# A change to a kernel

A Trainium2 kernel in raw Bass. Each change is traced through the code before it is run; then its result is given, and at the end why.

## The inputs

From the reference program:

~~~python
kernel_name = 'mk_adj_ffn_d2_adj_r2_7bce83'
~~~

The reference program's inputs, by name, type and shape:

~~~text
x: float32 [128, 64, 256]
adj: float32 [128, 64, 64]
nodemask: float32 [128, 64]
L0_gnn_Wqk: float32 [256, 512]
L0_gnn_Wv: float32 [256, 256]
L0_ffn_wg: float32 [256, 8]
L0_ffn_bg: float32 [8]
L0_ffn_w1: float32 [8, 256, 512]
L0_ffn_w3: float32 [8, 256, 512]
L0_ffn_w2: float32 [8, 512, 256]
L1_gnn_W1: float32 [256, 256]
L1_gnn_b1: float32 [256]
L1_gnn_W2: float32 [256, 256]
L1_gnn_b2: float32 [256]
L1_gnn_W3: float32 [256, 256]
L1_gnn_b3: float32 [256]
L1_ffn_Wg: float32 [256, 16]
L1_ffn_bg: float32 [16]
L1_ffn_We: float32 [16, 256, 256]
L1_ffn_be: float32 [16, 256]
~~~

## The kernel

This version passes the check below. Parts that the changes do not touch are left out, as marked.

~~~python
from contextlib import ExitStack
import concourse.bass as bass
from concourse import mybir
from concourse.bass import IndirectOffsetOnAxis, ds
F32 = mybir.dt.float32
F32R = mybir.dt.float32r
I32 = mybir.dt.int32
U32 = mybir.dt.uint32
ALU = mybir.AluOpType
ACT = mybir.ActivationFunctionType
AX = mybir.AxisListType
P = 128
GRAPHS, NODES, D = 128, 64, 256
TOKENS = GRAPHS * NODES
TILES = TOKENS // P
GT = 4
GROUPS = TILES // GT
KD = D // P
E0, F0 = 8, 512
KF = F0 // P
E1 = 16
CHUNK_G = (3, 4, 6, 3)
CHUNKS = len(CHUNK_G)
CHUNK_T = tuple(GT * n for n in CHUNK_G)
CHUNK_T0 = tuple(sum(CHUNK_T[0:i]) for i in range(CHUNKS))
HT = max(CHUNK_T)
FIRST = 2
FG = sum(CHUNK_G[0:FIRST])
XS = 7
REGION_T = TILES + 1
MOST_PAD = E0 * (P - 1) // P
FI = 2 * GT * FG - MOST_PAD
ITEMS = 2 * TILES + MOST_PAD
PART_ITEMS = (FI, ITEMS - FI)
ROWS = (E0 * REGION_T + MOST_PAD) * P
V0 = D + 2 * E0
WEIGHTS = 2 * KD * F0 + KF * D
LOADS = 2 * E0
EPS = 1e-5
JITTER2 = 2.0 * 0.01
ATT_SCALE = 1.0 / float(D) ** 0.5
CONST = {}
_at = 0
for _name, _n in (("ident", P), ("ones", P), ("eps", GT), ("minus_half", GT), ("minus_one", GT),
                  ("before", P), ("half_of", P), ("own_tile", GT),
# ... lines 46 to 50 left out
CONST_COLS = _at
CONST_FIRST = CONST["before"][1]
def wait(eng, sem, value):
    if isinstance(value, int) and value <= 0:
        return
    eng.wait_ge(sem, value)
class At:
    def __init__(self, h, parity, shift=0):
        self.n = 2 * h + parity + shift
        self.slot = (parity + shift) % 2
        self.used = h + (parity + shift) // 2
class At4:
    def __init__(self, h, quarter, shift=0):
        self.n = 4 * h + quarter + shift
        self.slot, self.used = (quarter + shift) % 2, 2 * h + (quarter + shift) // 2
        self.x_slot = (quarter + shift) % 4
def straight4(first, last, body):
    for k in range(first, last):
        body(k // 4, k % 4)
def straight(first, last, body):
    for k in range(first, last):
        body(k // 2, k % 2)
def looped(eng, first, last, body):
    with eng.Fori(first // 2, last // 2, 1) as h:
        body(h, 0)
        body(h, 1)
def program(nc, x, adjT, maskT, wqkT, wv, wvT, wg0, bg0, w1, w3, w2, gw, gb, wg1, bg1, we, be, const, out):
    ctx = ExitStack()
    with ctx:
        def sb(name, shape, dt=F32):
            return ctx.enter_context(nc.sbuf_tensor(name, shape, dt))
        def sem(name):
            return ctx.enter_context(nc.semaphore(name))
        def dram(name, rows):
            return nc.dram_tensor(name, [rows, D], F32, kind="Internal").ap()
# ... lines 86 to 106 left out
        def const_of(name, rows=P):
            n, at = CONST[name]
            return cst[0:rows, at:at + n]
        ident = const_of("ident")
        class Carve:
            def __init__(self, at):
                self.at = at
            def __call__(self, n, pattern=None, **sizes):
                part = work[:, self.at:self.at + n]
                self.at += n
                return part.rearrange(pattern, **sizes) if pattern else part
# ... lines 118 to 209 left out
        bank = [ctx.enter_context(nc.psum_tensor(f"bank{i}", [P, 512], F32)) for i in range(5)]
        bank56 = ctx.enter_context(nc.psum_tensor("bank56", [P, 2, 512], F32))
        bank += [bank56[:, 0], bank56[:, 1]]
        bank.append(ctx.enter_context(nc.psum_tensor("bank7", [P, 512], F32)))
        z_bank, v_bank = (bank[2], bank[3]), (bank[4], bank[1])
        RANKS = 160
# ... lines 216 to 329 left out
        EARLY, CONSTS = 1, 10
        SPLIT = 4
        SCATTER_FROM = 7
        UNITS = (3, 3, 3, 3, 4, 4, 4, 4, 0)
        TILES_BEFORE_LOAD = (9, 6, 7, 6, 4, 4)
        ROUTE_AT = (4, 8, 14)
        GATE_STEPS, EXP_AFTER = 10, 3
        blk = ctx.enter_context(nc.Block())
        def tokens4(t, g):
            return t[ds(g * (GT * P), GT * P), :].rearrange("(j p) n -> p j n", p=P)
# ... lines 340 to 357 left out
        def _(sp):
            def load(dst, src, done):
                sp.dma_start(dst, src).then_inc(done, 16)
            def by_k(w):
                return w.rearrange("(k p) n -> p k n", p=P)
            def load_x(g):
                if g >= XS:
                    sp.wait_ge(x1_n1_out[g % XS], 32 * (g // XS))
                sp.dma_start(x_sb[:, g % XS], tokens4(x, g)).then_inc(xin_in[g % XS], 16)
            def load_adj(slot, n, sem_in):
                for b in range(2):
                    rows = slice(b * NODES, (b + 1) * NODES)
                    sp.dma_start(adj_sb[rows, slot, :, rows],
                                 adjT[ds(n * (GT * 2), GT * 2), :, :]
                                 .rearrange("(j b) p n -> b p j n", b=2)[b]).then_inc(sem_in, 16)
            def load_adj_a(g):
                wait(sp, agg_mm, GT * (g - 1))
                load_adj(g % 2, g, adj_in[g % 2])
            def store_x1(g):
                sp.wait_ge(x1_done, g + 1)
                sp.dma_start(tokens4(x1_dram, g), x_sb[:, g % XS]).then_inc(x1_n1_out[g % XS], 16)
            def store_n1(g):
                sp.wait_ge(n1_done, g + 1)
                sp.dma_start(tokens4(n1_dram, g), x_sb[:, g % XS]).then_inc(x1_n1_out[g % XS], 16)
# ... lines 382 to 415 left out
            def rows_of(i):
                return ds(sp.value_load(row_of[0:1, ds(i.n, 1)], min_val=0, max_val=ROWS - P), P)
            def load_rows(i):
                wait(sp, xsT_mm, i.n - 1)
                sp.dma_start(xs[:, i.slot], xs_dram[rows_of(i), :]).then_inc(xs_in[i.slot], 16)
            def store_rows(i):
                sp.wait_ge(y_ready, i.n + 1)
                sp.dma_start(ys_dram[ds(i.n * P, P), :], y_sb[:, i.slot]).then_inc(ys_out[i.slot], 16)
            def stage_f(h, par):
                load_rows(At(h, par))
                store_rows(At(h, par, -4))
            def all_scattered(groups):
                for s in range(2):
                    sp.wait_ge(scattered[s], ((groups + 1 - s) // 2) * GT * 2 * 16)
            def pad(experts):
                for e in experts:
                    row = sp.value_load(pad_i[0:1, e:e + 1], min_val=0, max_val=ROWS - P)
                    sp.dma_start(xs_dram[ds(row, P), :], zero[:, :]).then_inc(rows_zeroed, 16)
            def load_c(g):
                wait(sp, half_sum, g.n)
                sp.dma_start(x1_sb[:, :, :], tokens4(x1_dram, g.n)).then_inc(x1_in, 16)
            def load_adj_c(g):
                wait(sp, a_mm[2], 2 * (g.n - 1))
                load_adj(g.slot, g.n, adjc_in[g.slot])
# ... lines 440 to 456 left out
            for g in range(GROUPS - XS, GROUPS):
                sp.wait_ge(x1_n1_out[g % XS], 32 * (g // XS + 1))
            load_c(At4(0, 0))
            for par in range(2):
                load_adj_c(At4(0, par))
            looped(sp, FI + 5, ITEMS - 1, stage_f)
            straight(ITEMS - 1, ITEMS, stage_f)
            straight(ITEMS, ITEMS + 4, lambda h, par: store_rows(At(h, par, -4)))
            def store_out(g):
                sp.wait_ge(out_done, g.n + 1)
                sp.dma_start(tokens4(out, g.n), outc[:, g.slot]).then_inc(out_out[g.slot], 16)
            def load_we(g):
                load_experts(sp, g, (0, 1), sp_held)
            def stage_c(nxt2, nxt, prev, prev2):
                def body(h, par):
                    if nxt:
                        load_adj_c(At4(h, par, 1))
                    if nxt2:
                        load_c(At4(h, par, 2))
                    if prev:
                        load_we(At4(h, par, -1))
                    if prev2:
                        store_out(At4(h, par, -2))
                return body
            load_c(At4(0, 1))
            straight4(0, 1, stage_c(True, False, False, False))
            straight4(1, 2, stage_c(True, True, True, False))
            straight4(2, 4, stage_c(True, True, True, True))
            straight4(4, 12, stage_c(True, True, True, True))
            straight4(12, GROUPS - 2, stage_c(True, True, True, True))
            straight4(GROUPS - 2, GROUPS - 1, stage_c(False, True, True, True))
            straight4(GROUPS - 1, GROUPS, stage_c(False, False, True, True))
            last, prior = At4(GROUPS // 4, 0, -1), At4(GROUPS // 4, 0, -2)
            load_experts(sp, last, (0,), sp_held)
            store_out(prior)
            for pair in range(2):
                sp.wait_ge(out_done, GROUPS + pair)
# ... lines 494 to 500 left out
        def _(pool):
# ... lines 502 to 505 left out
            def rsqrt(n, at, mv, mv_sem, ve, ve_sem, rstd, pow_sem, shift, rstd_sem):
                tiles = slice(at, at + GT)
                pool.wait_ge(mv_sem, n + 1)
                pool.tensor_tensor(ve[:, tiles], mv[:, tiles, 1], const_of("eps"), ALU.add).then_inc(ve_sem, 1)
                pool.wait_ge(ve_sem, 2 * n + 1)
                pool.tensor_tensor(rstd[:, tiles], ve[:, tiles], const_of("minus_half"), ALU.pow).then_inc(pow_sem, 1)
                pool.wait_ge(pow_sem, n + 1)
                pool.tensor_tensor(shift[:, tiles], mv[:, tiles, 0], rstd[:, tiles], ALU.mult).then_inc(ve_sem, 1)
                pool.wait_ge(ve_sem, 2 * (n + 1))
                pool.tensor_tensor(shift[:, tiles], shift[:, tiles], const_of("minus_one"), ALU.mult
                                   ).then_inc(rstd_sem, 1)
            def rsqrt_x(g):
                rsqrt(g, GT * g, mv1, mv1_done, ve1, ve1_done, rstd1, pow1_done, shift1, rstd1_done)
            def rsqrt_x1(g):
                rsqrt(g, GT * g, mv2, mv2_done, ve2, ve2_done, rstd2, pow2_done, shift2, rstd2_done)
            def load_for_scatter(q):
                wait(pool, scattered[q % 2], 2 * GT * 16 * (q // 2))
                pool.wait_ge(x1_n1_out[q % XS], 32 * (q // XS + 1))
                pool.dma_start(xg[:, q % 2], tokens4(n1_dram, q)).then_inc(xg_in[q % 2], 16)
# ... lines 525 to 537 left out
            def matrix(w, e):
                src = (w1, w3, w2)[w]
                return src[ds(e, 1), :, :].rearrange("e (k p) n -> p (e k) n", p=P)
            def as_rows(part, w):
                return part.rearrange("p (k n) -> p k n", n=(F0, F0, D)[w])
            def load_raw(e):
                for w in range(3):
                    pool.dma_start(as_rows(w_raw[w], w), matrix(w, e)).then_inc(raw_in[w], 16)
            def in_ring(t, w, slot):
                at = slot * WEIGHTS + w * KD * F0
                return t[:, at:at + KD * F0]
            def load_hi(e, slot):
                for w in range(3):
                    pool.dma_start(as_rows(in_ring(w_hi, w, slot), w), matrix(w, e)).then_inc(hi_in[w], 16)
# ... lines 552 to 579 left out
                if g in (0, 3):
                    load_raw(g // 3)
                    load_hi(g // 3, g // 3)
                if g == 6:
                    load_raw(2)
                    load_for_scatter(0)
                    load_for_scatter(1)
                now = UNITS[g - SCATTER_FROM] if g >= SCATTER_FROM else 0
                for u in range(now):
                    if unit == 0:
                        rsqrt_x(g + 2)
                        pool.wait_ge(routed, 1)
                    elif unit == CHUNK_T0[1]:
                        rsqrt_x(g + 2)
                        pool.wait_ge(routed, 2)
                    elif u == 2 and unit > CHUNK_T0[1] + 2 and g + 2 < GROUPS:
                        rsqrt_x(g + 2)
                    elif u == 2 and 2 < unit < CHUNK_T0[1]:
                        rsqrt_x(g + 2)
                    scatter(unit // GT, unit % GT)
                    unit += 1
                if not now and g + 2 < GROUPS:
                    rsqrt_x(g + 2)
            for unit in range(unit, GT * FG):
                scatter(unit // GT, unit % GT)
            rsqrt_x1(GROUPS - 2)
            rsqrt_x1(GROUPS - 1)
            unit = GT * FG
            pool.wait_ge(routed, 3)
            for q, tiles in zip(range(2, E0), TILES_BEFORE_LOAD):
                for unit in range(unit, unit + tiles):
                    if unit == CHUNK_T0[3]:
                        pool.wait_ge(routed, 4)
                    scatter(unit // GT, unit % GT)
                unit += 1 if tiles else 0
                prepare(q, q, q % 2)
            assert unit > CHUNK_T0[3]
            for unit in range(unit, TILES):
                scatter(unit // GT, unit % GT)
            for q in (E0, E0 + 1):
                prepare(q, q - E0, q % 2)
            def gather_slots(g):
                wait(pool, x2_done, g.n - 1)
                pool.wait_ge(slots_copied, GROUPS + g.n)
                pool.sem_inc(pool_held, 1)
                pool.tensor_copy(slot_now[:, g.slot],
                                 y_slot[:, ds(g.n * GT, GT), :].rearrange("p j c -> p (j c)")
                                 ).then_inc(slots_copied, 1)
                pool.wait_ge(slots_copied, GROUPS + g.n + 1)
                pool.sem_inc(pool_held, 1)
            def gather_rows(g, tiles):
                for j in tiles:
                    for c in range(2):
                        at = slot_now[:, g.slot, 2 * j + c:2 * j + c + 1].bitcast(U32)
                        pool.indirect_dma_start(yg[:, g.slot, j, c], None, ys_dram,
                                                IndirectOffsetOnAxis(ap=at, axis=0)).then_inc(yg_in[g.slot], 16)
            def gather_y(g):
                gather_slots(g)
                gather_rows(g, range(GT))
            def norm2(g):
                rsqrt(g.n, 0, mv1, mv3_done, ve1, ve3_done, rstd1, pow3_done, shift1, rstd3_done)
            def stage_c(nxt2, nxt, cur):
                def body(h, par):
                    if nxt2:
                        gather_y(At4(h, par, 2))
                    if nxt:
                        norm2(At4(h, par, 1))
                    if cur:
                        rsqrt(At4(h, par).n, 0, mv2, mv4_done, ve2, ve4_done, rstd2, pow4_done, shift2, rstd4_done)
                return body
            with pool.Fori(E0 // 2 + 1, E0 - 1, 1) as h:
                prepare(2 * h, 2 * h - E0, 0)
                prepare(2 * h + 1, 2 * h + 1 - E0, 1)
            prepare(LOADS - 2, E0 - 2, 0)
            prepare(LOADS - 1, E0 - 1, 1, more=False)
            pool.wait_ge(w_ready, LOADS)
            pool.wait_ge(y_placed, 1)
            for s in range(2):
                pool.wait_ge(scattered[s], 2 * GT * 16 * GROUPS // 2)
            last = [pool.value_load(out_of[0:1, s:s + 1], min_val=16, max_val=16 * ITEMS) for s in range(2)]
            for s in range(2):
                pool.wait_ge(ys_out[s], last[s])
                pool.sem_inc(pool_held, 1)
            gather_y(At4(0, 0))
            gather_slots(At4(0, 1))
            gather_rows(At4(0, 1), range(0, 2))
            norm2(At4(0, 0))
            gather_rows(At4(0, 1), range(2, GT))
            straight4(0, 4, stage_c(True, True, True))
            straight4(4, 12, stage_c(True, True, True))
            straight4(12, GROUPS - 2, stage_c(True, True, True))
            straight4(GROUPS - 2, GROUPS - 1, stage_c(False, True, True))
            straight4(GROUPS - 1, GROUPS, stage_c(False, False, True))
        @blk.scalar
        def _(act):
            def copy_mp():
                for b in range(KD):
                    act.wait_ge(mp_mm, b + 1)
                    act.activation(zvw[:, b, 0:D], bank[2 + b][:, 0:D], ACT.Copy).then_inc(mp_ready, 1)
            def copy_xnT(i):
                act.wait_ge(xnT_mm, i + 1)
                wait(act, agg_mm, 2 * i - 2)
                at = 2 * (i % 2)
                act.activation(xnT[:, at:at + 2].rearrange("p j k n -> p (j k n)"), bank[0][:, :], ACT.Copy
                               ).then_inc(xnT_ready, 1)
            def copy_zv(t):
                act.wait_ge(zg_mm, t + 1)
                act.activation(z_sb[:, t % GT], z_bank[t % 2][:, 0:D], ACT.Copy, scale=mask[:, t:t + 1]
                               ).then_inc(z_ready, 1)
                act.activation(xv_wg[:, t], z_bank[t % 2][:, D:V0], ACT.Copy).then_inc(xv_ready, 1)
                act.wait_ge(v_mm, t + 1)
                wait(act, x1_done, t // GT - 1)
                act.activation(v_sb[:, t // GT % 2, t % GT], v_bank[t % 2][:, 0:D], ACT.Copy
                               ).then_inc(v_ready, 1)
            def norm_tile(dst, src, rstd, shift, t):
                return act.activation(dst, src, ACT.Identity, scale=rstd[:, t:t + 1], bias=shift[:, t:t + 1])
            def norm_x(g, half):
                act.wait_ge(rstd1_done, g + 1)
                wait(act, w_dot, GT * (g - 1))
                for j in (2 * half, 2 * half + 1):
                    norm_tile(xn[:, g % 2, j], x_sb[:, g % XS, j], rstd1, shift1, GT * g + j).then_inc(xn_done, 1)
            def norm_x1(g):
                act.wait_ge(rstd2_done, g + 1)
                act.wait_ge(x1_n1_out[g % XS], 32 * (g // XS) + 16)
                for j in range(GT):
                    x1 = x_sb[:, g % XS, j]
                    ins = norm_tile(x1, x1, rstd2, shift2, GT * g + j)
                ins.then_inc(n1_done, 1)
            def exp_w(g):
                act.wait_ge(w_sub_done, g + 1)
                wait(act, w_rcp_done, g)
                for b in range(2):
                    act.activation(w_exp[:, b], bank[7][0:GT, b * NODES:(b + 1) * NODES], ACT.Exp, bias=w_neg[:, b:b + 1],
                                   accum_out=w_sum[:, b:b + 1]).then_inc(w_exp_done, 1)
            def prob(g):
                act.wait_ge(w_rcp_done, g + 1)
                wait(act, p_mm, g)
                for b in range(2):
                    act.activation(w_prob[:, b], w_exp[:, b], ACT.Copy, scale=w_rcp[:, b:b + 1]).then_inc(w_prob_done, 1)
            def route_exp_of(part, k):
                act.wait_ge(route_exp, 6 * part + 2 * k + 1)
                tiles = CHUNK_T[part]
                act.activation(r_b[:, 0:tiles, :], r_a[:, 0:tiles, :], ACT.Exp).then_inc(route_exp, 1)
# ... lines 723 to 751 left out
            def gelu(i):
                act.wait_ge(w1_mm, i.n + 1)
                wait(act, h_done, i.n - 1)
                act.activation(g_sb[:, i.slot], bank[2 + i.slot][:, :], ACT.Gelu).then_inc(gelu_done, 1)
            def hi_h(i):
                act.wait_ge(hsT_mm, i.n + 1)
                wait(act, y_mm, i.n)
                act.activation(hsT_hi[:, i.slot], bank[0][:, :], ACT.Copy).then_inc(hsT_hi_ready, 1)
            def hi_x(i):
                act.wait_ge(xsT_mm, i.n + 1)
                wait(act, w3_mm, i.n - 1)
                act.activation(xsT_hi[:, i.slot], bank[1][:, 0:D], ACT.Copy).then_inc(xsT_hi_ready, 1)
            def stage_f(first, second, third):
                def body(h, par):
                    if third:
                        hi_h(At(h, par, -2))
                    if first:
                        hi_x(At(h, par))
                    if second:
                        gelu(At(h, par, -1))
                return body
# ... lines 773 to 775 left out
            norm_x1(GROUPS - 2)
            straight(0, 1, stage_f(True, False, False))
            norm_x1(GROUPS - 1)
            straight(1, 2, stage_f(True, True, False))
            straight(2, 6, stage_f(True, True, True))
            route_exp_of(3, 0)
# ... lines 782 to 787 left out
            straight(ITEMS - 1, ITEMS, stage_f(True, True, True))
            straight(ITEMS, ITEMS + 1, stage_f(False, True, True))
            straight(ITEMS + 1, ITEMS + 2, stage_f(False, False, True))
            def norm_rows(dst, src, rstd, shift):
                return [act.activation(dst[:, j], src[:, j], ACT.Identity, scale=rstd[:, j:j + 1],
                                       bias=shift[:, j:j + 1]) for j in range(GT)]
            def norm_x2(g):
                act.wait_ge(rstd3_done, g.n + 1)
                wait(act, a_mm[0], 2 * (g.n - 1))
                norm_rows(n2[:, g.slot], x23[:, g.x_slot], rstd1, shift1)[-1].then_inc(n2_done, 1)
            def norm_x3(g, pair):
                act.wait_ge(rstd4_done, g.n + 1)
                wait(act, n3T_mm, 2 * g.n)
                for j in (2 * pair, 2 * pair + 1):
                    act.activation(n3[:, j], x23[:, g.x_slot, j], ACT.Identity, scale=rstd2[:, j:j + 1],
                                   bias=shift2[:, j:j + 1]).then_inc(n3_done, 1)
            norm_x2(At4(0, 0))
            for s in range(2):
                act.wait_ge(scattered[s], 2 * GT * 16 * GROUPS // 2)
            def copy_a(g, layer, pair):
                act.wait_ge(a_mm[layer], 2 * g.n + pair + 1)
                act.activation(hT[:, 2 * pair:2 * pair + 2].rearrange("p j k n -> p (j k n)"),
                               bank[pair][:, :], ACT.Copy).then_inc(a_ready[layer], 1)
            def relu(g, layer, pair):
                act.wait_ge(b_added[layer], 2 * g.n + pair + 1)
                act.activation(hrelu[:, 2 * pair:2 * pair + 2], hsum[:, 2 * pair:2 * pair + 2],
                               ACT.Relu).then_inc(relu_done[layer], 1)
            def copy_n3T(g, pair):
                act.wait_ge(n3T_mm, 2 * g.n + pair + 1)
                wait(act, out_mm, 2 * (g.n - 2) + pair + 1)
                wait(act, m_done, g.n - 1)
                act.activation(n3T[:, g.slot, 2 * pair:2 * pair + 2].rearrange("p j k n -> p (j k n)"),
                               bank[4 + pair][:, :], ACT.Copy).then_inc(n3T_ready, 1)
            def exp_lg(g):
                act.wait_ge(gate_step, GATE_STEPS * g.n + EXP_AFTER)
                act.activation(lg_e[:, :], lg_k[:, :], ACT.Exp, accum_out=lg_s[:, 2:3]).then_inc(lg_exp, 1)
            def stage_c(nxt, cur, prev):
                def body(h, par):
                    g, gp = At4(h, par), At4(h, par, -1)
                    if cur:
                        copy_a(g, 0, 0)
                        copy_a(g, 0, 1)
                        relu(g, 0, 0)
                        relu(g, 0, 1)
                        copy_a(g, 1, 0)
                        copy_a(g, 1, 1)
                    if prev:
                        norm_x3(gp, 0)
                    if cur:
                        relu(g, 1, 0)
                    if prev:
                        norm_x3(gp, 1)
                    if cur:
                        relu(g, 1, 1)
                    if prev:
                        copy_n3T(gp, 0)
                        copy_n3T(gp, 1)
                    if cur:
                        copy_a(g, 2, 0)
                        copy_a(g, 2, 1)
                    if nxt:
                        norm_x2(At4(h, par, 1))
                    if prev:
                        exp_lg(gp)
                return body
            act.wait_ge(w_ready, LOADS)
            straight4(0, 1, stage_c(True, True, False))
            straight4(1, 4, stage_c(True, True, True))
            straight4(4, 12, stage_c(True, True, True))
            straight4(12, GROUPS - 1, stage_c(True, True, True))
            straight4(GROUPS - 1, GROUPS, stage_c(False, True, True))
            straight4(GROUPS, GROUPS + 1, stage_c(False, False, True))
            load_experts(act, At4(GROUPS // 4, 0, -1), (1,), act_held)
        @blk.tensor
        def _(pe):
# ... lines 863 to 905 left out
            def p_to_columns(g):
                pe.wait_ge(w_prob_done, 2 * (g + 1))
                pe.matmul(bank[7][:, P:P + GT], w_prob[:, :, :].rearrange("j g n -> j (g n)"),
                          ident[0:GT, 0:GT], start=True, stop=True).then_inc(p_mm, 1)
# ... lines 910 to 957 left out
            pe.wait_ge(rank_read, FIRST)
            pe.wait_ge(p_col_done, GROUPS)
            def rows_transposes(i):
                pe.wait_ge(xs_in[i.slot], 16 * (i.used + 1))
                wait(pe, xsT_ready, i.n)
                for k in range(KD):
                    mm = pe.transpose(bank[1][:, k * P:(k + 1) * P], xs[:, i.slot, k * P:(k + 1) * P], ident)
                mm.then_inc(xsT_mm, 1)
            def three_passes(to, hi, lo, w_columns, depth):
                n = to.shape[1]
                for a, w in ((hi, w_hi), (hi, w_lo), (lo, w_hi)):
                    for k in range(depth):
                        mm = pe.matmul(to, a[:, k * P:(k + 1) * P], w[:, ds(w_columns + k * n, n)],
                                       start=(a is hi and w is w_hi and k == 0),
                                       stop=(a is lo and k == depth - 1))
                return mm
            def load_number(i):
                return pe.value_load(load_of[0:1, ds(i.n, 1)], min_val=1, max_val=LOADS)
            def place(load):
                return (load + 1) % 2 * WEIGHTS
            def up(i, load):
                pe.wait_ge(xsT_ready, i.n + 1)
                wait(pe, h_done, i.n - 1)
                for w, done in ((0, w1_mm), (1, w3_mm)):
                    three_passes(bank[2 + 2 * w + i.slot][:, :], xsT_hi[:, i.slot], xsT_lo[:, i.slot],
                                 place(load) + w * KD * F0, KD).then_inc(done, 1)
            def h_transposes(i):
                pe.wait_ge(h_done, i.n + 1)
                wait(pe, hsT_ready, i.n)
                for k in range(KF):
                    mm = pe.transpose(bank[0][:, k * P:(k + 1) * P], h_sb[:, i.slot, k * P:(k + 1) * P], ident)
                mm.then_inc(hsT_mm, 1)
            def down(i):
                load = load_number(i)
                pe.wait_ge(hsT_ready, i.n + 1)
                wait(pe, y_ready, i.n)
                three_passes(bank[6][:, 0:D], hsT_hi[:, i.slot], hsT_lo[:, i.slot],
                             place(load) + 2 * KD * F0, KF).then_inc(y_mm, 1)
            def stage_f(first, second, third):
                def body(h, par):
                    if second:
                        load = load_number(At(h, par, -1))
                        pe.wait_ge(w_ready, load)
                    if third:
                        h_transposes(At(h, par, -2))
                    if first:
                        rows_transposes(At(h, par))
                    if second:
                        up(At(h, par, -1), load)
                    if third:
                        down(At(h, par, -2))
                return body
            straight(0, 1, stage_f(True, False, False))
            straight(1, 2, stage_f(True, True, False))
            route_ranks(2)
            straight(2, 11, stage_f(True, True, True))
            route_ranks(3)
            straight(11, 12, stage_f(True, True, True))
            looped(pe, 12, FI - 1, stage_f(True, True, True))
            pe.wait_ge(tabled, 2)
            looped(pe, FI - 1, ITEMS - 1, stage_f(True, True, True))
            straight(ITEMS - 1, ITEMS, stage_f(True, True, True))
            straight(ITEMS, ITEMS + 1, stage_f(False, True, True))
            straight(ITEMS + 1, ITEMS + 2, stage_f(False, False, True))
            def times_adj(g, layer, pairs=(0, 1)):
                for pair in pairs:
                    if layer == 0:
                        pe.wait_ge(n2_done, g.n + 1)
                        pe.wait_ge(adjc_in[g.slot], 32 * (g.used + 1))
                        src = n2[:, g.slot]
                        wait(pe, a_ready[2], 2 * (g.n - 1) + pair + 1)
                    else:
                        pe.wait_ge(relu_done[layer - 1], 2 * g.n + pair + 1)
                        src = hrelu
                        pe.wait_ge(a_ready[layer - 1], 2 * g.n + pair + 1)
                    for j in range(2):
                        for k in range(KD):
                            mm = pe.matmul(bank[pair][:, (j * KD + k) * P:(j * KD + k + 1) * P],
                                           src[:, 2 * pair + j, k * P:(k + 1) * P],
                                           adj_sb[:, g.slot, 2 * pair + j], start=True, stop=True)
                    mm.then_inc(a_mm[layer], 1)
            def times_w(g, layer, pairs=(0, 1)):
                for pair in pairs:
                    pe.wait_ge(a_ready[layer], 2 * g.n + pair + 1)
                    if layer == 0:
                        wait(pe, b_added[2], 2 * (g.n - 1) + pair + 1)
                    else:
                        pe.wait_ge(b_added[layer - 1], 2 * g.n + pair + 1)
                    for j in range(2):
                        for k in range(KD):
                            mm = pe.matmul(bank[2 + pair][:, j * D:(j + 1) * D], hT[:, 2 * pair + j, k],
                                           gw_sb[:, layer, k], start=(k == 0), stop=(k == KD - 1))
                    mm.then_inc(b_mm[layer], 1)
            def n3_transposes(g):
                for pair in range(2):
                    pe.wait_ge(n3_done, GT * g.n + 2 * pair + 2)
                    wait(pe, n3T_ready, 2 * g.n - 2 + pair + 1)
                    if pair == 0:
                        wait(pe, gate_taken, g.n)
                    for j in range(2):
                        for k in range(KD):
                            mm = pe.transpose(bank[4 + pair][:, (j * KD + k) * P:(j * KD + k + 1) * P],
                                              n3[:, 2 * pair + j, k * P:(k + 1) * P], ident)
                    mm.then_inc(n3T_mm, 1)
            def graph_logits(g):
                pe.wait_ge(m_done, g.n + 1)
                for k in range(KD):
                    mm = pe.matmul(bank[4][0:2 * GT, 0:E1], m_T[:, k].rearrange("p j g -> p (j g)"), wg1_sb[:, k],
                                   start=(k == 0), stop=(k == KD - 1))
                mm.then_inc(lg_mm, 1)
            def spread_gate(g):
                pe.wait_ge(spread_done, g.n + 1)
                pe.matmul(bank[4][:, E1:E1 + GT], const_of("half_of", 2 * GT),
                          spread[:, :], start=True, stop=True).then_inc(spread_mm, 1)
            def graph_expert(g, pair):
                pe.wait_ge(we_in[g.slot][pair], 16 * GT * (g.used + 1))
                pe.wait_ge(n3T_ready, 2 * g.n + pair + 1)
                wait(pe, ysum_done, 2 * (g.n - 1) + pair + 1)
                for j in range(2):
                    for k in range(KD):
                        for b in range(2):
                            rows = slice(b * NODES, (b + 1) * NODES)
                            mm = pe.matmul(bank[6 + pair][rows, j * D:(j + 1) * D],
                                           n3T[:, g.slot, 2 * pair + j, k, rows], we_sb[:, g.slot, 2 * pair + j, b, k],
                                           start=(k == 0), stop=(k == KD - 1))
                mm.then_inc(out_mm, 1)
            def stage_c(cur, prev, prev2):
                def body(h, par):
                    g, gp, gpp = (At4(h, par, d) for d in (0, -1, -2))
                    if cur:
                        times_adj(g, 0)
                        times_w(g, 0)
                        times_adj(g, 1, (0,))
                    if prev2:
                        spread_gate(gpp)
                    if cur:
                        times_adj(g, 1, (1,))
                        times_w(g, 1)
                    if prev2:
                        graph_expert(gpp, 0)
                    if prev:
                        n3_transposes(gp)
                    if cur:
                        times_adj(g, 2)
                        times_w(g, 2, (0,))
                    if prev:
                        graph_logits(gp)
                    if cur:
                        times_w(g, 2, (1,))
                    if prev2:
                        graph_expert(gpp, 1)
                return body
            straight4(0, 1, stage_c(True, False, False))
            pe.wait_ge(y_ready, ITEMS)
            straight4(1, 2, stage_c(True, True, False))
            straight4(2, 4, stage_c(True, True, True))
            straight4(4, GROUPS, stage_c(True, True, True))
            last, prior = At4(GROUPS // 4, 0, -1), At4(GROUPS // 4, 0, -2)
            spread_gate(prior)
            n3_transposes(last)
            graph_logits(last)
            graph_expert(prior, 0)
            graph_expert(prior, 1)
            spread_gate(last)
            graph_expert(last, 0)
            graph_expert(last, 1)
        @blk.vector
        def _(dve):
            def norm_stats(g, src, st, st_sem, mv, mv_sem, used_sem):
                wait(dve, mv_sem, g.n)
                for j in range(GT):
                    ins = dve.bn_stats(st[:, j], src[:, j])
                ins.then_inc(st_sem, 1)
                dve.wait_ge(st_sem, g.n + 1)
                wait(dve, used_sem, g.n)
                dve.sem_inc(dve_held, 1)
                for j in range(GT):
                    ins = dve.bn_aggr(mv[:, j], st[:, j])
                ins.then_inc(mv_sem, 1)
            def stats(g, st, st_sem, mv, mv_sem):
                wait(dve, mv_sem, g)
                for j in range(GT):
                    ins = dve.bn_stats(st[:, j], x_sb[:, g % XS, j])
                ins.then_inc(st_sem, 1)
                dve.wait_ge(st_sem, g + 1)
                for j in range(GT):
                    ins = dve.bn_aggr(mv[:, GT * g + j], st[:, j])
                ins.then_inc(mv_sem, 1)
            def stats_x(g):
                dve.wait_ge(xin_in[g % XS], 16 * (g // XS + 1))
                stats(g, st1, st1_done, mv1, mv1_done)
            def stats_x1(g):
                dve.wait_ge(x1_done, g + 1)
                stats(g, st2, st2_done, mv2, mv2_done)
            def dot_w(t):
                dve.wait_ge(agg_mm, t + 1)
                u = bank56[:, t % 2, 0:D]
                dve.tensor_tensor_reduce(u, u, xn[:, t // GT % 2, t % GT], mask_s[:, t:t + 1], 0.0, ALU.mult, ALU.add,
                                         w_col[:, t:t + 1]).then_inc(w_dot, 1)
            def sub_max(g):
                rows = bank[7][0:GT, 0:P].rearrange("j (g n) -> j g n", g=2)
                dve.wait_ge(w_row, g + 1)
                dve.tensor_reduce(w_max[:, :], rows, AX.X, ALU.max).then_inc(w_max_done, 1)
                dve.wait_ge(w_max_done, g + 1)
                dve.tensor_scalar(w_neg[:, :], w_max[:, :], -1.0, None, ALU.mult).then_inc(w_sub_done, 1)
            def one_over_sum(g):
                dve.wait_ge(w_exp_done, 2 * (g + 1))
                dve.reciprocal(w_rcp[:, :], w_sum[:, :]).then_inc(w_rcp_done, 1)
            def add_x1(g):
                tiles = range(GT * g, GT * (g + 1))
                dve.wait_ge(p_mm, g + 1)
                dve.tensor_copy(p_col[:, GT * g:GT * (g + 1)], bank[7][:, P:P + GT]).then_inc(p_col_done, 1)
                dve.wait_ge(p_col_done, g + 1)
                dve.wait_ge(v_ready, GT * (g + 1))
                for t in tiles:
                    x1 = x_sb[:, g % XS, t % GT]
                    ins = dve.scalar_tensor_tensor(out=x1, in0=v_sb[:, g % 2, t % GT], scalar=p_col[:, t:t + 1],
                                                   in1=x1, op0=ALU.mult, op1=ALU.add)
                ins.then_inc(x1_done, 1)
            steps = [0]
            def step(ins):
                steps[0] += 1
                ins.then_inc(route_step, 1)
                dve.wait_ge(route_step, steps[0])
            def exp_taken(part, k):
                dve.wait_ge(route_exp, 6 * part + 2 * k + 2)
# ... lines 1184 to 1194 left out
                def over_e(self, v):
                    return v.unsqueeze(2).to_broadcast([P, self.T, E0])
                def over_t(self, v):
                    return v.unsqueeze(1).to_broadcast([P, self.T, E0])
# ... lines 1199 to 1213 left out
                def softmax(self):
                    exp_taken(self.part, 0)
                    step(dve.tensor_reduce(self.k, self.b, AX.X, ALU.add))
                    step(dve.reciprocal(self.k, self.k))
                    step(dve.tensor_tensor(self.p, self.b, self.over_e(self.k), ALU.mult))
# ... lines 1219 to 1246 left out
                def by_e(self, v):
                    return self.flat(v).rearrange("p (e t) -> p e t", e=E0)
                def flat(self, v):
                    return v.rearrange("p t e -> p (t e)")
# ... lines 1251 to 1258 left out
                def base(self):
                    return base[:, self.part - 1] if self.part else const_of("base")
# ... lines 1261 to 1282 left out
            def ends():
                step(dve.tensor_tensor_scan(n_end[:, :], const_of("ones")[:, 0:E0], n_f[:, :], 0.0,
                                            ALU.mult, ALU.add))
            def first_tables():
                tiles_of(base[:, FIRST - 1], 0)
                ends()
                step(dve.tensor_scalar(jump[:, :], n_f[:, :], -1.0, float(REGION_T), ALU.mult, ALU.add))
# ... lines 1290 to 1415 left out
            dot_w(TILES - 1)
            def add_x2(g, c):
                if c == 0:
                    wait(dve, out_done, g.n - 3)
                    dve.wait_ge(x1_in, 16 * (g.n + 1))
                    dve.wait_ge(yg_in[g.slot], 2 * GT * 16 * (g.used + 1))
                else:
                    dve.wait_ge(half_sum, g.n + 1)
                for j in range(GT):
                    ins = dve.scalar_tensor_tensor(
                        out=x23[:, g.x_slot, j], in0=yg[:, g.slot, j, c],
                        scalar=weight[:, ds(g.n * GT + j, 1), c],
                        in1=(x1_sb[:, j], x23[:, g.x_slot, j])[c], op0=ALU.mult, op1=ALU.add)
                ins.then_inc((half_sum, x2_done)[c], 1)
            def stats_x2(g):
                dve.wait_ge(x2_done, g.n + 1)
                norm_stats(g, x23[:, g.x_slot], st1, st3_done, mv1, mv3_done, n2_done)
            def lo_x(i):
                dve.wait_ge(xsT_hi_ready, i.n + 1)
                dve.tensor_tensor(xsT_lo[:, i.slot], bank[1][:, 0:D], xsT_hi[:, i.slot].bitcast(F32),
                                  ALU.subtract).then_inc(xsT_ready, 1)
            def lo_h(i):
                dve.wait_ge(hsT_hi_ready, i.n + 1)
                dve.tensor_tensor(hsT_lo[:, i.slot], bank[0][:, :], hsT_hi[:, i.slot].bitcast(F32),
                                  ALU.subtract).then_inc(hsT_ready, 1)
            def mul_h(i):
                dve.wait_ge(gelu_done, i.n + 1)
                dve.wait_ge(w3_mm, i.n + 1)
                wait(dve, hsT_mm, i.n - 1)
                dve.tensor_tensor(h_sb[:, i.slot], bank[4 + i.slot][:, :], g_sb[:, i.slot], ALU.mult
                                  ).then_inc(h_done, 1)
            def copy_y(i):
                dve.wait_ge(y_mm, i.n + 2)
                wait(dve, ys_out[i.slot], 16 * i.used)
                dve.tensor_copy(y_sb[:, i.slot], bank[6][:, 0:D]).then_inc(y_ready, 1)
            def stage_f(first, second, third):
                def body(h, par):
                    if third:
                        lo_h(At(h, par, -2))
                    if first:
                        lo_x(At(h, par))
                    if second:
                        mul_h(At(h, par, -1))
                    if third:
                        copy_y(At(h, par, -2))
                return body
# ... lines 1462 to 1465 left out
            stats_x1(GROUPS - 1)
            straight(0, 1, stage_f(True, False, False))
            route[2].near(1)
            route[2].weigh(1)
            straight(1, 2, stage_f(True, True, False))
            route[2].counts()
            route[2].places()
# ... lines 1473 to 1509 left out
            straight(ITEMS - 1, ITEMS, stage_f(True, True, True))
            straight(ITEMS, ITEMS + 1, stage_f(False, True, True))
            straight(ITEMS + 1, ITEMS + 2, stage_f(False, False, True))
            add_x2(At4(0, 0), 0)
            add_x2(At4(0, 0), 1)
            stats_x2(At4(0, 0))
            def add_bias(g, layer, pairs=(0, 1)):
                for pair in pairs:
                    part = hsum[:, 2 * pair:2 * pair + 2]
                    dve.wait_ge(b_mm[layer], 2 * g.n + pair + 1)
                    if layer:
                        dve.wait_ge(relu_done[layer - 1], 2 * g.n + pair + 1)
                    else:
                        wait(dve, x3_done, 2 * (g.n - 1) + pair + 1)
                    dve.tensor_tensor(part, bank[2 + pair].rearrange("p (j n) -> p j n", j=2),
                                      gb_sb[:, layer].unsqueeze(1).to_broadcast([P, 2, D]), ALU.add
                                      ).then_inc(b_added[layer], 1)
            def add_x3(g, pair):
                x3 = x23[:, g.x_slot, 2 * pair:2 * pair + 2]
# ... lines 1529 to 1539 left out
                    dve.wait_ge(st4_done, 2 * g.n + 2)
                    wait(dve, n3_done, GT * g.n)
                    dve.sem_inc(dve_held, 1)
                    for j in range(GT):
                        ins = dve.bn_aggr(mv2[:, j], st2[:, j])
                    ins.then_inc(mv4_done, 1)
            def graph_sum(g):
                dve.wait_ge(n3T_ready, 2 * g.n + 2)
                wait(dve, lg_mm, g.n)
                dve.tensor_reduce(m_T.rearrange("p k j b -> p j k b"),
                                  n3T[:, g.slot].rearrange("p j k (b n) -> p j k b n", b=2), AX.X, ALU.add
                                  ).then_inc(m_done, 1)
            gate_at = [0]
            def link(g, ins):
                gate_at[0] += 1
                ins.then_inc(gate_step, 1)
                dve.wait_ge(gate_step, GATE_STEPS * g.n + gate_at[0])
            def graph_pick(g):
                gate_at[0] = 0
                dve.wait_ge(lg_mm, g.n + 1)
                link(g, dve.scalar_tensor_tensor(out=lg[:, :], in0=bank[4][0:2 * GT, 0:E1], scalar=1.0 / NODES,
                                                 in1=bg1_sb[:, :], op0=ALU.mult, op1=ALU.add))
                link(g, dve.tensor_reduce(lg_s[:, 0:1], lg[:, :], AX.X, ALU.max))
                link(g, dve.tensor_scalar(lg_k[:, :], lg[:, :], lg_s[:, 0:1], None, ALU.subtract))
                link(g, dve.tensor_scalar(lg[:, :], lg[:, :], lg_s[:, 0:1], None, ALU.is_ge))
                link(g, dve.tensor_tensor(lg[:, :], lg[:, :], const_of("rev1", 2 * GT), ALU.mult))
                link(g, dve.tensor_reduce(lg_s[:, 1:2], lg[:, :], AX.X, ALU.max))
                link(g, dve.tensor_scalar(lg_s[:, 1:2], lg_s[:, 1:2], -1.0, float(E1), ALU.mult, ALU.add))
                wait(dve, out_done, g.n - 1)
                link(g, dve.tensor_copy(pick_i[:, g.slot:g.slot + 1], lg_s[:, 1:2]))
                dve.sem_inc(picked, 1)
            def graph_weight(g):
                dve.wait_ge(lg_exp, g.n + 1)
                link(g, dve.reciprocal(lg_s[:, 3:4], lg_s[:, 2:3]))
                wait(dve, spread_mm, g.n)
                link(g, dve.tensor_scalar(spread[:, :], const_of("own_tile", 2 * GT), lg_s[:, 3:4], None, ALU.mult))
                assert gate_at[0] == GATE_STEPS
                dve.sem_inc(spread_done, 1)
            def take_gate(g):
                dve.wait_ge(spread_mm, g.n + 1)
                wait(dve, out_done, g.n - 1)
                dve.tensor_copy(gate[:, g.slot], bank[4][:, E1:E1 + GT]).then_inc(gate_taken, 1)
            def finish(g, pair, last=False):
                dve.wait_ge(beg_in[g.slot][pair], GT * 16 * (g.used + 1))
                if pair == 0:
                    wait(dve, out_out[g.slot], 16 * g.used)
                    dve.wait_ge(gate_taken, g.n + 1)
                dve.wait_ge(out_mm, 2 * g.n + pair + 1)
                dve.tensor_tensor(outc[:, g.slot, 2 * pair:2 * pair + 2].rearrange("p j n -> p (j n)"),
                                  bank[6 + pair][:, :],
                                  beg[g.slot][:, 2 * pair:2 * pair + 2].rearrange("p j n -> p (j n)"),
                                  ALU.add).then_inc(ysum_done, 1)
                dve.wait_ge(ysum_done, 2 * g.n + pair + 1)
                for j in (2 * pair, 2 * pair + 1):
                    ins = dve.scalar_tensor_tensor(out=outc[:, g.slot, j], in0=outc[:, g.slot, j],
                                                   scalar=gate[:, g.slot, j:j + 1], in1=x23[:, g.x_slot, j],
                                                   op0=ALU.mult, op1=ALU.add)
                if pair or last:
                    ins.then_inc(out_done, 1)
            def stage_c(nxt, cur, prev, prev2, prev3):
                def body(h, par):
                    g1, g, gp, gpp, g3 = (At4(h, par, d) for d in (1, 0, -1, -2, -3))
                    if cur:
                        add_bias(g, 0)
                    if prev3:
                        finish(g3, 1)
                    if nxt:
                        add_x2(g1, 0)
                    if nxt:
                        add_x2(g1, 1)
                    if cur:
                        add_bias(g, 1, (0,))
                    if prev2:
                        take_gate(gpp)
                    if cur:
                        add_bias(g, 1, (1,))
                    if nxt:
                        stats_x2(g1)
                    if prev:
                        graph_sum(gp)
                    if prev2:
                        finish(gpp, 0)
                    if cur:
                        add_bias(g, 2, (0,))
                        add_x3(g, 0)
                        stats_x3(g, 0)
                    if prev:
                        graph_pick(gp)
                    if cur:
                        add_bias(g, 2, (1,))
                        add_x3(g, 1)
                        stats_x3(g, 1)
                    if prev:
                        graph_weight(gp)
                return body
            dve.wait_ge(w_ready, LOADS)
            for s in range(2):
                dve.wait_ge(ys_out[s], 16 * ((ITEMS + 1 - s) // 2))
                dve.wait_ge(scattered[s], 2 * GT * 16 * GROUPS // 2)
            straight4(0, 1, stage_c(True, True, False, False, False))
            straight4(1, 2, stage_c(True, True, True, False, False))
            straight4(2, 3, stage_c(True, True, True, True, False))
            straight4(3, 4, stage_c(True, True, True, True, True))
            straight4(4, 12, stage_c(True, True, True, True, True))
            straight4(12, GROUPS - 1, stage_c(True, True, True, True, True))
            straight4(GROUPS - 1, GROUPS, stage_c(False, True, True, True, True))
            last, prior, third = (At4(GROUPS // 4, 0, d) for d in (-1, -2, -3))
            finish(third, 1)
            take_gate(prior)
            graph_sum(last)
            graph_pick(last)
            finish(prior, 0)
            graph_weight(last)
            finish(prior, 1)
            take_gate(last)
            for pair in range(2):
                finish(last, pair, True)
def shape_constants():
    import numpy as np
    c = np.zeros((P, CONST_COLS), np.float32)
    i = np.arange(P)
    def put(name, value):
        n, at = CONST[name]
        c[:, at:at + n] = value
    put("ident", i[:, None] == i[None, :])
    put("before", i[:, None] < i[None, :])
    put("ones", 1.0)
    put("half_of", (i[:, None] % 2) == (i[None, :] // NODES))
    put("own_tile", (i[:, None] // 2) == np.arange(GT)[None, :])
    put("rev0", E0 - np.arange(E0))
    put("rev1", E1 - np.arange(E1))
    for part in range(CHUNKS):
# ... lines 1672 to 1681 left out
def kernel(x, adj, nodemask, L0_gnn_Wqk, L0_gnn_Wv, L0_ffn_wg, L0_ffn_bg, L0_ffn_w1, L0_ffn_w3, L0_ffn_w2,
# ... lines 1683 to 1686 left out
    from concourse.bass_utils import run_bass_kernel_spmd
    nc = bacc.Bacc("TRN2", target_bir_lowering=False, num_devices=1)
    arrays = {}
    def give(name, a):
        a = np.ascontiguousarray(a)
        arrays[name] = a
        return nc.dram_tensor(name, a.shape, mybir.dt.from_np(a.dtype), kind="ExternalInput").ap()
    def row(a):
        return np.asarray(a)
# ... lines 1696 to 1709 left out
    out = nc.dram_tensor("out", (TOKENS, D), F32, kind="ExternalOutput").ap()
# ... lines 1711 to 1714 left out
~~~

## The check

Each version is built for the chip and then run in the instruction-level simulator with its race detector on. The run must end, and the outputs must be finite and agree with the reference within bounds. A version can fail by a data race, a semaphore race, a deadlock, NaN or inf, wrong values, a read of memory that it has not written, or a refusal by the build. The simulator fills memory that was never written with NaN and refuses most reads of bytes that still belong to an earlier tile.

## Change 1, to the kernel above

~~~diff
--- before.py
+++ after.py
@@ -641,9 +641,12 @@
             def stage_c(nxt2, nxt, cur):
                 def body(h, par):
                     if nxt2:
-                        gather_y(At4(h, par, 2))
+                        gather_slots(At4(h, par, 2))
+                        gather_rows(At4(h, par, 2), range(0, 3))
                     if nxt:
                         norm2(At4(h, par, 1))
+                    if nxt2:
+                        gather_rows(At4(h, par, 2), range(3, GT))
                     if cur:
                         rsqrt(At4(h, par).n, 0, mv2, mv4_done, ve2, ve4_done, rstd2, pow4_done, shift2, rstd4_done)
                 return body
@@ -1019,8 +1022,8 @@
             straight(ITEMS - 1, ITEMS, stage_f(True, True, True))
             straight(ITEMS, ITEMS + 1, stage_f(False, True, True))
             straight(ITEMS + 1, ITEMS + 2, stage_f(False, False, True))
-            def times_adj(g, layer, pairs=(0, 1)):
-                for pair in pairs:
+            def times_adj(g, layer):
+                for pair in range(2):
                     if layer == 0:
                         pe.wait_ge(n2_done, g.n + 1)
                         pe.wait_ge(adjc_in[g.slot], 32 * (g.used + 1))
@@ -1081,18 +1084,21 @@
                                            n3T[:, g.slot, 2 * pair + j, k, rows], we_sb[:, g.slot, 2 * pair + j, b, k],
                                            start=(k == 0), stop=(k == KD - 1))
                 mm.then_inc(out_mm, 1)
-            def stage_c(cur, prev, prev2):
+            def stage_c(cur, prev, prev2, prev3):
                 def body(h, par):
-                    g, gp, gpp = (At4(h, par, d) for d in (0, -1, -2))
+                    g, gp, gpp, g3 = (At4(h, par, d) for d in (0, -1, -2, -3))
                     if cur:
                         times_adj(g, 0)
                         times_w(g, 0)
-                        times_adj(g, 1, (0,))
+                    if prev3:
+                        graph_expert(g3, 1)
+                    if cur:
+                        times_adj(g, 1)
+                        times_w(g, 1, (0,))
                     if prev2:
                         spread_gate(gpp)
                     if cur:
-                        times_adj(g, 1, (1,))
-                        times_w(g, 1)
+                        times_w(g, 1, (1,))
                     if prev2:
                         graph_expert(gpp, 0)
                     if prev:
@@ -1104,15 +1110,14 @@
                         graph_logits(gp)
                     if cur:
                         times_w(g, 2, (1,))
-                    if prev2:
-                        graph_expert(gpp, 1)
                 return body
-            straight4(0, 1, stage_c(True, False, False))
+            straight4(0, 1, stage_c(True, False, False, False))
             pe.wait_ge(y_ready, ITEMS)
-            straight4(1, 2, stage_c(True, True, False))
-            straight4(2, 4, stage_c(True, True, True))
-            straight4(4, GROUPS, stage_c(True, True, True))
-            last, prior = At4(GROUPS // 4, 0, -1), At4(GROUPS // 4, 0, -2)
+            straight4(1, 2, stage_c(True, True, False, False))
+            straight4(2, 3, stage_c(True, True, True, False))
+            straight4(3, GROUPS, stage_c(True, True, True, True))
+            last, prior, third = (At4(GROUPS // 4, 0, d) for d in (-1, -2, -3))
+            graph_expert(third, 1)
             spread_gate(prior)
             n3_transposes(last)
             graph_logits(last)
@@ -1601,10 +1606,10 @@
                     g1, g, gp, gpp, g3 = (At4(h, par, d) for d in (1, 0, -1, -2, -3))
                     if cur:
                         add_bias(g, 0)
+                    if nxt:
+                        add_x2(g1, 0)
                     if prev3:
                         finish(g3, 1)
-                    if nxt:
-                        add_x2(g1, 0)
                     if nxt:
                         add_x2(g1, 1)
                     if cur:
~~~

### Trace

**Step 1. The hunks.**
- Pool `stage_c`: `gather_y(g+2)` becomes `gather_slots` plus tiles 0..2, then `norm2(g+1)`, then tile 3. Touches `slot_now`, `yg`, `yg_in`, `slots_copied`.
- PE `times_adj`: the `pairs` parameter is dropped and both pairs always run (banks 0 and 1, `a_mm`).
- PE `stage_c`: `graph_expert(gpp, 1)` leaves the end of a trip. `graph_expert(g3, 1)` enters the next trip after `times_w(g, 0)`. `times_adj(g, 1)` is whole, and `spread_gate(gpp)` now sits between the halves of `times_w(g, 1)`. Touches bank 7, bank 4, `n3T`, `we_sb`, `out_mm`.
- PE driver: trips 0, 1, 2 and 3..GROUPS-1 take the new flags; the tail gains `graph_expert(third, 1)`.
- DVE `stage_c`: `add_x2(g1, 0)` moves ahead of `finish(g3, 1)`. Touches `x23`, `half_sum`, `out_done`, `outc`.

**Step 2. Pool split.** Could Pool stall between the two gather parts? In trip g, `norm2(g+1)` waits `mv3_done` for g+1. That needs `stats_x2(g+1)` on DVE, which needs `yg_in` of slot (g+1)%2 complete. Those rows were all issued in trip g-1, or for g = 0 by the prologue's `range(0, 2)` and `range(2, GT)`. Tile 3 of g+2 is not among them. Reuse of `yg` slot g%2 is guarded by `wait(pool, x2_done, g.n - 1)`, which is g+1 for group g+2 and means `add_x2(g, 1)` is done. Each group still posts 8 increments of 16, matching `2 * GT * 16`. The split itself creates no cycle.

**Step 3. `times_adj`.** Does any caller still pass `pairs`? The printed calls are `times_adj(g, 0)`, `times_adj(g, 1)` and `times_adj(g, 2)`. Pair 1 of layer 1 waits `relu_done[0]` and `a_ready[0]`, neither of which depends on `spread_gate`. The signature agrees with its use.

**Step 4. Delayed `graph_expert(g3, 1)`: order of `out_mm`.** The sequence on PE is (0,0) in trip 2, then (0,1) and (1,0) in trip 3, then (1,1) and (2,0) in trip 4. In the tail, `third` is GROUPS-3: (third,1), (prior,0), (prior,1), (last,0), (last,1). Count `2 * g.n + pair + 1` therefore still names the intended matmuls. In trip 3, (0,1) waits `n3T_ready` >= 2, posted by ACT's `copy_n3T` in its trip 1, and `ysum_done` only for values <= 0. Trip 4's (1,1) waits `ysum_done` >= 2, which comes from `finish(0, 1)`.

**Step 5. Buffers held longer.** Can `n3T` slot 0 be overwritten before (0,1) reads it? In trip 3 ACT runs `copy_n3T` for group 2, pair 1, after `wait(act, out_mm, 2 * (g.n - 2) + pair + 1)` = 2, which is exactly (0,1). For `we_sb`, the body of `load_experts` is left out, so its own waits are not visible. `graph_pick(2)` does wait `out_done` >= 1 before writing `pick_i`, and that count lies behind `out_mm` >= 2. Bank 7 is read by `finish(0, 1)` after the same `out_mm` value.

**Step 6. `spread_gate` placement.** Does DVE still meet it in a compatible order? DVE runs `add_bias(g, 1, (0,))`, `take_gate(gpp)`, `add_bias(g, 1, (1,))`. PE now runs `times_w(g, 1, (0,))`, `spread_gate(gpp)`, `times_w(g, 1, (1,))`. The two sequences line up. Bank 4 is next transposed into only after `wait(pe, gate_taken, g.n)`. No stall arises from this move.

**Step 7. DVE order, early trips.** The moved call opens with `wait(dve, out_done, g.n - 3)` where `g` is g1 = trip + 1.
- Trip 0: g1 = 1, value -2, skipped by `wait`.
- Trip 1: g1 = 2, value -1, skipped.
- Trip 2: g1 = 3, value 0, skipped.

These trips also have `prev3` False. Their relative order is unaffected.

**Step 8. Trip 3.** `straight4(3, 4, stage_c(True, True, True, True, True))` gives h = 0, par = 3. `At4(0, 3, 1)` has n = 4 and x_slot = (3+1) % 4 = 0. `At4(0, 3, -3)` has n = 0 and x_slot 0. The DVE order is now `add_bias(3, 0)`, `add_x2(4, 0)`, `finish(0, 1)`, `add_x2(4, 1)`. `add_x2(4, 0)` executes `wait_ge(out_done, 1)`.

Who has raised `out_done` by then? The printed increment is in `finish`: `if pair or last: ins.then_inc(out_done, 1)`. In trip 2, DVE ran `finish(gpp, 0)` for group 0 with pair = 0 and last = False, so it posted `ysum_done` but not `out_done`. The count is 0. The increment to 1 belongs to `finish(0, 1)`, which is the very next call on the same DVE stream, behind the wait.

**Step 9. Could another stream release it?** `out_done` is waited by SP in `store_out`, and no printed line on SP, Pool, ACT or PE increments it. `add_x3` and `stats_x3` are partly left out, but their visible counts are `st4_done`, `n3_done`, `dve_held` and `mv4_done`. The count's own users require one increment per group: `store_out` expects g.n + 1, and the tail expects `GROUPS + pair`. That matches one per `finish(g, 1)` plus two for the last group. A stray earlier increment would break those. The wait is real protection too: group 4 writes `x23[:, 0]`, which `finish(0, 1)` reads as `in1` for tiles 2 and 3.

**Step 10. Spread of the stall.** The Trainium skill's page on the PSUM buffer says that VectorE's queue is strict FIFO, so `finish(0, 1)` cannot pass the blocked instruction. PE may complete (0,1) and raise `out_mm` to 2, but only DVE could turn that into `out_done`. Pool's `norm2(4)` then waits for statistics that never come, and ACT and PE stop on later `b_added` counts. SP's `store_out(0)` waits on `out_done` >= 1 likewise. In general, trip g asks for g-2 while only g-3 groups are finished, so every trip from 3 on would have this self-wait.

**Step 11. Weighing.** The Pool split, the later expert matmul and the moved gate matmul each close on printed waits. The swap of `add_x2(g1, 0)` with `finish(g3, 1)` does not: DVE waits for its own later increment, on every schedule, at trip 3. No race was found on the way there. The forecast is a deadlock in the final phase, with `out_done` stuck at 0.

Verdict before the run: it deadlocks (chance of passing: 2 in 100).

### Result

The version deadlocked.

~~~text
DeadlockException: Deadlock detected!
simulate(): machine quiescent with 18 timeline(s) still parked — deadlock:
  Core 0: DVE waits for an instruction of its own.
  The program has branches, so an instruction said to be still to come may never run.
  Core 0: DVE is stuck at I-14189 (EventSemaphore, just before kernel.py:1430): out_done (Sem251) is 0 and must be >= 1. DVE I-14199 (TensorScalarPtr, kernel.py:1
~~~

## Trying a fix

Steps 8 and 9 found this fault: `out_done` is 0 and must be >= 1 at DVE I-14189, the guard of `add_x2(g1, 0)`. The message is cut at I-14199, likely the later `finish(g3, 1)` increment. The repair puts that producer first and keeps the guard.

~~~diff
--- before.py
+++ after.py
@@ -1607,8 +1607,8 @@
                     if cur:
                         add_bias(g, 0)
+                    if prev3:
+                        finish(g3, 1)
                     if nxt:
                         add_x2(g1, 0)
-                    if prev3:
-                        finish(g3, 1)
                     if nxt:
                         add_x2(g1, 1)
~~~

In trip 3 `finish(0, 1)` raises `out_done` to 1 before `add_x2(4, 0)` asks for it, and each later trip t has t-2 where t-2 is needed. PE issues `graph_expert(g3, 1)` after `times_w(g, 0)`, matching DVE's `add_bias(g, 0)` then `finish(g3, 1)`. The Pool split and PE moves close on printed waits. The left-out body of `load_experts` is the main remaining risk, since `we_sb` is now read a trip later; a pass is likely. Chance of passing: 91 in 100.

The patched version passed the check.

The run confirms that DVE's restored order clears the wait and that the check passes with the Pool and PE edits kept; no chip ran it. The patch cures the fault and adds no extra order. It gives up the change's DVE hunk, which placed `add_x2(g1, 0)` first. The remaining edits passed together, so none is proven alone, and the left-out body of `load_experts` was never inspected.

## Why change 1 failed

The rule is that a wait on an engine's own count needs its increment earlier in that engine's stream. It comes from the code's program order; the skill pages add that VectorE is strict FIFO. Before the change, `finish(g3, 1)` stood first and met the guard each time. A chip would be harmed as well: the skill's hang page lists unsatisfiable waits as a cause of hangs (not run).

The trace in hindsight. The verdict of the trace was right and reached the true cause. Step 8 decided it, and step 9 holds as well.

One statement in step 10 is too wide: "every trip from 3 on would have this self-wait". GROUPS is 64 / 4 = 16, and trip 15 is `stage_c(False, True, True, True, True)`, with no `add_x2`. The pattern covers trips 3 to 14.

Step 10 is also wrong about PE, which does not stop on a `b_added` count. In trip 3 PE comes first to `n3_transposes` for group 2, whose `wait(pe, gate_taken, g.n)` asks for 2. Only `take_gate` for group 1 can post that, and it stands behind the blocked wait on DVE. ACT does stop on `b_added[1]`, in `relu(g, 1, 0)`.

Step 5 left the waits inside `load_experts` open because its body is not printed, and step 9 left open the hidden parts of `add_x3` and `stats_x3`. The reported count settles that no hidden line had raised `out_done`. The pass of the patched version, which keeps the Pool and PE edits, supports steps 2 to 6 in the simulator only.

To carry over. When calls are reordered within one engine's pipelined loop body, evaluate each wait inside the calls whose order changed, from the first trip where its value is positive, and check that the increment meeting it is not issued later in that same stream.
